# A change to a kernel

A Trainium2 kernel in raw Bass. Each change is traced through the code before it is run; then its result is given, and at the end why.

## The inputs

From the reference program:

~~~python
kernel_name = 'mk_cond_seq_d2_seqx_r4_b43e31'
~~~

The reference program's inputs, by name, type and shape:

~~~text
x: float32 [32, 256, 256]
cond_1024: float32 [32, 256]
L0_cond_w_norm1: float32 [256]
L0_cond_t1_w1: float32 [256, 256]
L0_cond_t1_b1: float32 [256]
L0_cond_t1_w2: float32 [256, 512]
L0_cond_t1_b2: float32 [512]
L0_cond_w_norm2: float32 [256]
L0_cond_t2_w1: float32 [256, 256]
L0_cond_t2_b1: float32 [256]
L0_cond_t2_w2: float32 [256, 512]
L0_cond_t2_b2: float32 [512]
L0_cond_wq: float32 [256, 256]
L0_cond_bq: float32 [256]
L0_cond_wk: float32 [256, 256]
L0_cond_bk: float32 [256]
L0_cond_wv: float32 [256, 256]
L0_cond_bv: float32 [256]
L0_cond_wo: float32 [256, 256]
L0_cond_bo: float32 [256]
L0_cond_w_gate: float32 [256, 1024]
L0_cond_w_up: float32 [256, 1024]
L0_cond_w_down: float32 [1024, 256]
L1_cond_ln_g: float32 [256]
L1_cond_ln_b: float32 [256]
L1_cond_Wg: float32 [256, 256]
L1_cond_bg: float32 [256]
L1_cond_Wb: float32 [256, 256]
L1_cond_bb: float32 [256]
L1_cond_Wqkv: float32 [768, 256]
L1_cond_bqkv: float32 [768]
L1_cond_Wp: float32 [256, 256]
L1_cond_bp: float32 [256]
L1_cond_W1: float32 [1024, 256]
L1_cond_b1: float32 [1024]
L1_cond_W2: float32 [256, 1024]
L1_cond_b2: float32 [256]
~~~

## The kernel

This version passes the check below. Parts that the changes do not touch are left out, as marked.

~~~python
from contextlib import ExitStack
import numpy as np
import concourse.bass as bass
from concourse import mybir
ALU = mybir.AluOpType
ACT = mybir.ActivationFunctionType
AX_X = mybir.AxisListType.X
F32 = mybir.dt.float32
F32R = mybir.dt.float32r
P = 128
B = 32
S = 256
D = 256
# ... lines 14 to 16 left out
KT = D // P
TT = S // P
# ... lines 19 to 21 left out
HALF = SLOTS // 2
# ... lines 23 to 25 left out
RING = 3
# ... lines 27 to 46 left out
NVEC = 36
C_W1 = (0, 256)
C_W2 = (512, 1024)
C_GB = 1536
SMALL = 2048
class Events:
    def __init__(self, sem, layer):
# ... lines 54 to 73 left out
        self.msA = sem(f"msA{layer}")
        self.rstdA = sem(f"rstdA{layer}")
        self.scaledA = sem(f"scaledA{layer}")
        self.turnedA = sem(f"turnedA{layer}")
        self.affineA = sem(f"affineA{layer}")
        self.highA = sem(f"highA{layer}")
        self.lowA = sem(f"lowA{layer}")
# ... lines 81 to 116 left out
def build_program(nc, x, w_all, w_small, vecs, condT, rows, tables, out):
    mid = nc.dram_tensor("mid", (B, S, D), F32, kind="Internal").ap()
    gs_rows = nc.dram_tensor("gs_rows", (B, 2 * D), F32, kind="Internal").ap()
    with ExitStack() as ctx:
        def sb(name, shape, dt=F32):
            return ctx.enter_context(nc.sbuf_tensor(name, shape, dt))
        def sem(name):
            return ctx.enter_context(nc.semaphore(name))
        wh = [sb(f"wh{c}", [P, WCOLS], F32R) for c in range(4)]
        wl = [sb(f"wl{c}", [P, WCOLS], F32R) for c in range(4)]
        with nc.sbuf_tensor("stacks01", [P, RING - 1, SLOTS, 2, S], F32), \
             nc.sbuf_tensor("stage12", [P, 2, WCOLS], F32) as stage12:
            pass
        stack = sb("stack", [P, RING, SLOTS, 2, S], F32R)
        with nc.sbuf_tensor("stage0", [P, WCOLS], F32) as stage0:
            pass
        hid_h = sb("hid_h", [P, FT, S], F32R)
        with nc.sbuf_tensor("stage3", [P, WCOLS], F32) as stage3:
# ... lines 135 to 137 left out
        val = sb("val", [P, RING, TT, H, HD + 1])
        rope = sb("rope", [P, 2, S])
        x_in = sb("x_in", [P, TT, D])
        x_res = sb("x_res", [P, TT, D])
        x_mid = sb("x_mid", [P, TT, D])
        x_ffn = sb("x_ffn", [P, TT, D])
        xn = sb("xn", [P, TT, D])
        nf = sb("nf", [P, KT, S])
        nah, nal = sb("nah", [P, KT, S], F32R), sb("nal", [P, KT, S], F32R)
        nbh, nbl = sb("nbh", [P, KT, S], F32R), sb("nbl", [P, KT, S], F32R)
        qk = sb("qk", [P, KT, 2, S])
        qk_sw = sb("qk_sw", [P, 2, S])
        qk_hl = sb("qk_hl", [P, KT, 4, S], F32R)
        gated = sb("gated", [P, 2, 2, S])
        oT = sb("oT", [P, 4, S])
        ath, atl = sb("ath", [P, KT, S], F32R), sb("atl", [P, KT, S], F32R)
        mod = sb("mod", [P, 6, KT, B])
        vec = sb("vec", [P, NVEC])
        cond = sb("cond", [P, KT, B])
        hT = sb("hT", [P, KT, B])
        tmp_s = sb("tmp_s", [P, 4, B])
        ident = sb("ident", [P, P])
        attn = xn
        xnA = [x_in, qk_sw]
        obias = sb("obias", [2, 2, D], F32R)
        stage = [stage0[:, :], stage12[:, 0, :], stage12[:, 1, :], stage3[:, :]]
        stage2 = probs[:, 1, :, :, :].rearrange("p k j s -> p (k j s)")
        small = probs[:, :, :, :, :].rearrange("p g k j s -> p g (k j s)")
        bvb = oT[:, 0:2, 0:P]
        bo_row = oT[0:1, 2:4, :]
        mod_part = x_res[:, 0, 0:4 * B]
# ... lines 169 to 171 left out
        ones = sb("ones", [P, S])
# ... lines 173 to 176 left out
        mv = [sb("mva", [P, TT, 2]), sb("mvb", [P, TT, 2])]
        ms = [sb("msa", [P, TT]), sb("msb", [P, TT])]
        rstd = [sb("rstda", [P, TT]), sb("rstdb", [P, TT])]
        mhalf = sb("mhalf", [P, TT])
        zero = sb("zero", [P, TT])
        turn_mark = sb("turn_mark", [P, 1])
        rc = sb("rc", [P, TT, H])
        x_outs = [x_ffn, gated[:, 1]]
        swaps = [qk_sw[:, :, :], gated[:, 1]]
        gs = gated[:, 0]
        bank = [ctx.enter_context(nc.psum_tensor(f"bank{k}", [P, 512], F32)) for k in range(8)]
# ... lines 188 to 193 stand in the diff
        consts = sem("consts")
        presets = sem("presets")
        ones_in = sem("ones_in")
        ones_in_last = sem("ones_in_last")
        split_h = [sem(f"split_h{c}") for c in range(4)]
        split_l = [sem(f"split_l{c}") for c in range(4)]
        split2_h, split2_l = sem("split2_h"), sem("split2_l")
        z_made, gb_made, mod_made = sem("z_made"), sem("gb_made"), sem("mod_made")
        z_taken, z_exp = sem("z_taken"), sem("z_exp")
        hidden = sem("hidden")
        mods = sem("mods")
        mods1 = sem("mods1")
        gs_turned, gs_copied, gs_stored = sem("gs_turned"), sem("gs_copied"), sem("gs_stored")
# ... lines 207 to 210 left out
        ev = [Events(sem, 0), Events(sem, 1)]
# ... lines 212 to 225 left out
        def ring_uses(L):
            n = ev[L]
            if L == 0:
                uses = [("out", -2, n.res_added, 1, 1), ("d0", -3, n.ffn_added0, 1, 1), ("q0", 1, n.qk_biased, 4, 2),
# ... lines 230 to 233 left out
                        ("U1", -2, n.multed, 4, 2), ("TA", 2, n.affineA, 2, 2), ("G2", -2, n.gelued, 4, 3), ("U2", -2, n.multed, 4, 3),
                        ("oT", -1, n.a_low, 1, 1), ("G3", -2, n.gelued, 4, 4), ("U3", -2, n.multed, 4, 4)]
            else:
                uses = [("o0", -2, n.o_normed, 2, 1), ("o1", -2, n.o_normed, 2, 2), ("q0", 1, n.qk_biased, 4, 2),
                        ("oT", -2, n.a_low, 1, 1), ("q1", 1, n.qk_biased, 4, 4), ("out", -2, n.res_added, 1, 1),
                        ("mA", 0, n.m_taken, 2, 1), ("TA", 2, n.affineA, 2, 2), ("V", 1, n.v_taken, 1, 1),
# ... lines 240 to 253 left out
        def wait_dense(eng, L, i, name):
            if is_last_ffn(L, i, name):
                k = LAST_FFN.index(name)
                if k >= 2:
                    wait(eng, (ev[0].multed if k % 2 else ev[0].gelued), B - 1, PAIRS, k // 2)
# ... lines 259 to 262 left out
            for back in range(1, 2 * n):
                k = u - 3 * back
                it, slot = k // n, k % n
                _, off, s, per, c = uses[slot]
# ... lines 267 to 274 left out
        def rope_slots(i, stage):
            if isinstance(i, int) and 0 <= i < 2:
                return ((9, 11), (12, 14), (13, 15))[stage]
            return ((6, 8), (9, 12), (10, 13))[stage]
        def peeled(step, first, last):
            for i in range(first, last):
                step(i, i % RING)
        def looped(eng, step):
            with eng.Fori(FIRST_LOOPED, LAST_LOOPED - RING + 1, RING) as r:
                for j in range(RING):
                    step(r + j, (FIRST_LOOPED + j) % RING)
        block = ctx.enter_context(nc.Block())
        @block.tensor
        def _(pe):
            mm = nc.tensor.matmul
            def exact(o, pairs, start=True, stop=True):
                n = len(pairs)
                for k, ((ah, al), (bh, bl)) in enumerate(pairs):
                    mm(o, ah, bh, start=start and k == 0, stop=False, skip_group_check=True)
                    mm(o, al, bh, start=False, stop=False, skip_group_check=True)
                    last = mm(o, ah, bl, start=False, stop=stop and k == n - 1, skip_group_check=True)
                return last
            def turn(o, a):
                return mm(o, a, ident[:, :], start=True, stop=True, is_transpose=True)
# ... lines 299 to 305 stand in the diff
            def net_out(net):
                pe.wait_ge(hidden, net + 1)
                for m in range(4):
                    for k in range(KT):
                        last = mm(bank[2][:, (4 * net + m) * B:(4 * net + m + 1) * B],
                                  small[:, k, C_W2[net] + m * P:C_W2[net] + (m + 1) * P], hT[:, k, :],
                                  start=k == 0, stop=k == KT - 1)
                last.then_inc(mod_made, 1)
            def bias_row(L, weights):
                o = row_bank[L]
                pe.wait_ge(spread_done, L + 1)
                for k in range(KT):
                    mm(o, bvb[:, k, :], weights[:, k * 1024 + 768:(k + 1) * 1024], start=k == 0, stop=False)
                mm(o, ones[0:1, 0:P], bo_row[0:1, L, :], start=False, stop=True).then_inc(row_made, 1)
            def layer(L):
                n = ev[L]
                def w(hl, k, a, b):
                    return hl[:, k * 1024 + a:k * 1024 + b]
                def scores(b, r, h):
# ... lines 325 to 330 left out
                    for q in range(TT):
                        last = mm(s_bank[h % 2][:, q * S:(q + 1) * S], stack[p0:p0 + ROWS, r, sl, 0, q * P:(q + 1) * P],
                                  stack[p0:p0 + ROWS, r, sl, 1, :], start=True, stop=True)
                    last.then_inc(n.s_made, 1)
                def scores_t(b, r, h):
# ... lines 336 to 341 left out
                    for k in range(TT):
                        last = mm(t_bank[h % 2][:, k * S:(k + 1) * S], stack[p0:p0 + ROWS + 1, r, sl, 1, k * P:(k + 1) * P],
                                  stack[p0:p0 + ROWS + 1, r, sl, 0, :], start=True, stop=True)
                    last.then_inc(n.t_made, 1)
                def pv(b, r, g):
# ... lines 347 to 350 left out
                    for k in range(TT):
                        for j in range(4):
                            last = mm(o_bank[32 * j:32 * j + HD + 1, 0:S], val[:, r, k, 4 * g + j, :],
                                      probs[:, g % 2, k, j, :], start=k == 0, stop=k == TT - 1, skip_group_check=True)
                    last.then_inc(n.pv_made, 1)
                def o_turn(i, m, b, tt):
# ... lines 357 to 359 left out
                    for g in range(4):
                        last = turn(o[:, g * P:(g + 1) * P], oT[:, g, tt * P:(tt + 1) * P])
                    last.then_inc(n.o_turned, 1)
                def x_turn(i, m, b, name, src, ready, per, made):
# ... lines 364 to 366 left out
                    for t in range(KT):
                        for tt in range(TT):
                            last = turn(o[:, t * S + tt * P:t * S + (tt + 1) * P], src[:, tt, t * P:(t + 1) * P])
                    last.then_inc(made, 1)
                def project_qk(i, m, b, t, q):
                    o = dense(L, i, m, f"q{t}")
                    if q == 0:
                        if t == 0:
                            wait(pe, n.highA, b, 1, 1)
                            wait(pe, n.lowA, b, 1, 1)
                        wait_dense(pe, L, i, f"q{t}")
                    c = (2 * t + q) * P
                    last = exact(o[:, q * S:(q + 1) * S], [((w(wh[0], k, c, c + P), w(wl[0], k, c, c + P)),
                                                           (nah[:, k, :], nal[:, k, :])) for k in range(KT)])
                    if q == 1:
                        last.then_inc(n.qk_made, 1)
                def project_v(i, m, b, tt):
# ... lines 384 to 387 left out
                    last = exact(o[:, tt * D:(tt + 1) * D], [((nah[:, k, c], nal[:, k, c]),
                                                             (w(wh[0], k, 512, 768), w(wl[0], k, 512, 768))) for k in range(KT)])
# ... lines 390 to 405 left out
                def max_turn(i, m, b, half):
                    name = "m" + "AB"[half]
                    o = dense(L, i, m, name)
                    wait(pe, n.maxed, b, H, 8 * half + 8)
# ... lines 410 to 447 left out
                def dense_work(i, m, h):
# ... lines 449 to 463 left out
                    else:
# ... lines 465 to 476 left out
                        if h == 12 and act_of(i + 2):
                            x_turn(i, m, i + 2, "TA", xnA[L], n.scaledA, TT, n.turnedA)
                        if h in (13, 15) and act_of(i + 1):
                            project_v(i, m, i + 1, h // 15)
                def first_part(i, m, woven=None):
                    r_s, r_t = m, (m - 1) % RING
# ... lines 483 to 492 left out
                def second_part(i, m):
                    r_t = (m - 1) % RING
# ... lines 495 to 502 left out
                    if L == 0:
# ... lines 504 to 507 left out
                        ffn_up(i, m, 1)
                        if act_of(i + 2):
                            x_turn(i, m, i + 2, "TA", xnA[L], n.scaledA, TT, n.turnedA)
                        ffn_pair(i, m, 2)
                        if act_of(i - 1):
                            x_turn(i, m, i - 1, "oT", attn, n.o_normed, TT, n.a_turned)
                        ffn_pair(i, m, 3)
                def step(i, m, woven=None):
                    first_part(i, m, woven)
                    second_part(i, m)
                return step, first_part, second_part, dense_work, ffn_gate, ffn_up, ffn_out
            (step0, first_part0, second_part0, _, ffn_gate, ffn_up, ffn_out) = layer(0)
# ... lines 520 to 547 stand in the diff
            peeled(step[0], 1, 2)
            for c in range(1, 4):
                pe.wait_ge(split_h[c], 1)
                pe.wait_ge(split_l[c], 1)
            peeled(step[0], 2, FIRST_LOOPED)
            pe.wait_ge(ones_in_last, 16 * 2)
            looped(pe, step[0])
            peeled(step[0], LAST_LOOPED, B)
            def first_input(h):
                if h == 12:
                    pe.wait_ge(ev[0].ffn_added1, B - 2)
                dense_work1(-2, 1, h)
            first_part0(B, B % RING, first_input)
            pe.wait_ge(ev[1].affineA, 2)
            second_part0(B, B % RING)
            first_part0(B + 1, (B + 1) % RING)
            pe.wait_ge(staged2, 32)
            bias_row(1, stage2)
            ffn_gate(B + 1, 0, 0)
            ffn_up(B + 1, 0, 0)
            pe.wait_ge(ev[0].affineB, 2 * B)
            pe.wait_ge(ev[0].ffn_added0, B - 1)
            pe.wait_ge(ev[0].ffn_added1, B - 1)
# ... lines 571 to 586 left out
            pe.wait_ge(ev[0].ffn_added0, B)
            pe.wait_ge(ev[0].ffn_added1, B)
# ... lines 589 to 592 left out
        def _(dve):
# ... lines 594 to 599 left out
            V.memset(ones[:, :], 1.0).then_inc(consts, 1)
# ... lines 601 to 603 left out
            V.memset(o_bank[:, :], 0.0).then_inc(presets, 1)
            V.memset(mx[:, :, :, :], 0.0).then_inc(presets, 1)
            dve.wait_ge(consts, 3)
            V.tensor_copy(ones_r[:, :], ones[0:2, 0:P]).then_inc(presets, 1)
            def net_hidden(net):
                dve.wait_ge(z_exp, net + 1)
                link(V.tensor_scalar(tmp_s[:, 2:4, :], tmp_s[:, 2:4, :], 1.0, None, ALU.add))
                link(V.reciprocal(tmp_s[:, 2:4, :], tmp_s[:, 2:4, :]))
                if net == 1:
                    dve.wait_ge(mod_made, 1)
                V.tensor_tensor(hT[:, :, :], tmp_s[:, 0:2, :], tmp_s[:, 2:4, :], ALU.mult).then_inc(hidden, 1)
            def net_mods(net):
                dve.wait_ge(mod_made, net + 1)
                for m in range(4):
                    last = V.tensor_scalar(mod_part[:, m * B:(m + 1) * B], bank[2][:, (4 * net + m) * B:(4 * net + m + 1) * B],
                                           vec[:, V_B2[net] + m:V_B2[net] + m + 1], None, ALU.add)
                link(last)
                for t in range(KT):
                    V.tensor_scalar(mod[:, 2 * net, t, :], mod_part[:, t * B:(t + 1) * B], 1.0,
                                    vec[:, V_W[net] + t:V_W[net] + t + 1], ALU.add, ALU.mult)
                    last = V.tensor_copy(mod[:, 2 * net + 1, t, :], mod_part[:, (2 + t) * B:(3 + t) * B])
                last.then_inc(mods1, 1)
                dve.wait_ge(mods1, net + 1)
            def spread(L):
                for k in range(KT):
                    last = V.tensor_scalar(bvb[:, k, :], ones[:, 0:P], vec[:, V_BV[L] + k:V_BV[L] + k + 1],
                                           1.0 if L == 0 else D ** -0.5, ALU.mult, ALU.mult)
                last.then_inc(spread_done, 1)
# ... lines 632 to 637 left out
            def layer(L):
                n = ev[L]
                def maxima(b, h):
                    half, sl, par = h // 8, (h // 2) % HALF, h % 2
# ... lines 642 to 646 left out
                def stats(b, which, src, made):
                    if which == 0:
                        wait(dve, n.x_loaded, b, 16, 16)
                        wait(dve, n.rstdA, b - 1, 1, 1)
                    else:
                        wait(dve, n.rstdB, b - 1, 1, 1)
                    for tt in range(TT):
                        V.bn_stats(st6[which][:, tt, :], src[:, tt, :]).then_inc(made, 1)
                    wait(dve, made, b, 6, 2)
                    V.memset(turn_mark[:, :], 0.0)
                    for tt in range(TT):
                        V.bn_aggr(mv[which][:, tt, :], st6[which][:, tt, :]).then_inc(made, 1)
                    wait(dve, made, b, 6, 4)
                    if L == 0:
                        V.tensor_tensor(ms[which][:, :], mv[which][:, :, 0], mv[which][:, :, 0], ALU.mult).then_inc(made, 1)
                        wait(dve, made, b, 6, 5)
                        V.scalar_tensor_tensor(out=ms[which][:, :], in0=ms[which][:, :], scalar=EPS, in1=mv[which][:, :, 1],
                                               op0=ALU.add, op1=ALU.add).then_inc(made, 1)
                    else:
                        V.tensor_scalar(ms[which][:, :], mv[which][:, :, 1], EPS, None, ALU.add).then_inc(made, 2)
                def scale_x(b, which, src, dst, ready, done):
                    wait(dve, ready, b, 1, 1)
                    for tt in range(TT):
                        if L == 0:
                            V.tensor_scalar(dst[:, tt, :], src[:, tt, :], rstd[which][:, tt:tt + 1], None,
                                            ALU.mult).then_inc(done, 1)
                        else:
                            V.tensor_scalar(dst[:, tt, :], src[:, tt, :], mv[which][:, tt, 0:1], rstd[which][:, tt:tt + 1],
                                            ALU.subtract, ALU.mult).then_inc(done, 1)
                def norm_high(b, hi, ready, high, used, last, per):
                    wait(dve, ready, b, 2, 2)
                    wait(dve, used, last, per, per)
                    V.tensor_copy(hi[:, :, :], nf[:, :, :]).then_inc(high, 1)
                def norm_low(b, hi, lo, high, low):
                    wait(dve, high, b, 1, 1)
                    V.tensor_tensor(lo[:, :, :], nf[:, :, :], hi[:, :, :].bitcast(F32), ALU.subtract).then_inc(low, 1)
# ... lines 683 to 721 left out
                def add_ffn(i, m, b, tt):
# ... lines 723 to 726 left out
                    V.tensor_tensor(x_ffn[:, tt, :], o[:, 0:D], x_ffn[:, tt, :], ALU.add).then_inc(n.ffn_added1 if tt else n.ffn_added0, 1)
                def gate_up(i, m, b, p):
# ... lines 729 to 733 left out
                def hid_lower(b, p):
# ... lines 735 to 738 left out
                def ffn_mult(i, m, p):
                    if act_of(i - 2):
                        gate_up(i, m, i - 2, p)
                        hid_lower(i - 2, p)
                def more_of_layer1(i, m, h):
                    if h == 1 and act_of(i - 2):
                        add_res(i, m, i - 2)
                        stats(i - 2, 1, x_mid, n.msB)
                    if h == 3 and act_of(i - 2):
                        wait(dve, n.a_turned, i - 2, 1, 1)
                        scale_x(i - 2, 1, x_mid, xn, n.rstdB, n.scaledB)
                    if h in (4, 11) and act_of(i - 3):
                        add_ffn(i, m, i - 3, h // 11)
                    if h in rope_slots(i, 0) and act_of(i + 1):
                        times_cos(i + 1, rope_slots(i, 0).index(h))
                    if h == 7 and act_of(i - 2):
                        norm_high(i - 2, nbh, n.affineB, n.highB, n.up_made, i - 3, PAIRS)
                        norm_low(i - 2, nbh, nbl, n.highB, n.lowB)
                    if h in rope_slots(i, 2) and act_of(i + 1):
                        qk_lower(i + 1, rope_slots(i, 2).index(h))
                def more_of_layer2(i, m, h):
# ... lines 760 to 765 left out
                    if h == 8 and act_of(i + 2):
                        stats(i + 2, 0, x_in, n.msA)
                    if h == 10 and act_of(i + 2):
                        wait(dve, n.turnedA, i + 1, 1, 1)
                        scale_x(i + 2, 0, x_in, xnA[L], n.rstdA, n.scaledA)
                    if h == 11 and act_of(i - 2):
                        add_res(i, m, i - 2)
                    if h == 12 and act_of(i - 2):
                        stats(i - 2, 1, x_mid, n.msB)
                    if h == 15 and act_of(i - 2):
                        wait(dve, n.finished, i - 3, 1, 1)
                        scale_x(i - 2, 1, x_mid, xn2, n.rstdB, n.scaledB)
                    if h == 15 and act_of(i + 2):
                        norm_low(i + 2, nah, nal, n.highA, n.lowA)
                def first_part(i, m, woven=None):
                    for h in range(H):
# ... lines 782 to 785 left out
                        else:
                            more_of_layer2(i, m, h)
                        if woven is not None:
                            woven(h)
                def second_part(i, m):
                    if L == 0:
                        if act_of(i + 2):
                            stats(i + 2, 0, x_in, n.msA)
                        ffn_mult(i, m, 0)
                        if act_of(i + 2):
                            scale_x(i + 2, 0, x_in, xnA[L], n.rstdA, n.scaledA)
                        if act_of(i - 1):
                            norm_o(i, m, i - 1, 0)
                            norm_o(i, m, i - 1, 1)
                        ffn_mult(i, m, 1)
                        if act_of(i - 2):
                            gate_up(i, m, i - 2, 2)
                        if act_of(i + 2):
                            norm_high(i + 2, nah, n.affineA, n.highA, n.v_made, i + 1, 1)
                            norm_low(i + 2, nah, nal, n.highA, n.lowA)
                        if act_of(i - 2):
                            hid_lower(i - 2, 2)
                        if act_of(i - 1):
                            attn_low(i, m, i - 1)
                        ffn_mult(i, m, 3)
# ... lines 811 to 832 stand in the diff
                V.tensor_scalar(mod[:, 4, t, :], mod_part[:, t * B:(t + 1) * B], vec[:, V_LNG + t:V_LNG + t + 1], None, ALU.mult)
                last = V.scalar_tensor_tensor(out=mod[:, 5, t, :], in0=mod_part[:, t * B:(t + 1) * B],
# ... lines 835 to 851 stand in the diff
            peeled(step[0], 1, FIRST_LOOPED)
            looped(dve, step[0])
            peeled(step[0], LAST_LOOPED, B)
            step0(B, B % RING, lambda h: more_of_layer2(-2, 1, h))
            dve.wait_ge(ev[0].o_turned, 2 * B)
            spread(1)
            first_part0(B + 1, (B + 1) % RING)
            dve.wait_ge(split2_h, 1)
            V.tensor_tensor(wl[0][:, :], stage2, wh[0][:, :].bitcast(F32), ALU.subtract).then_inc(split2_l, 1)
            gate_up(B + 1, 0, B - 1, 0)
            hid_lower(B - 1, 0)
            row_parts(1)
            peeled(step[1], -1, 0)
            def last_ffn(h):
                if h in (2, 6, 11):
                    gate_up(B + 1, 0, B - 1, (2, 6, 11).index(h) + 1)
                if h in (3, 7, 12):
                    hid_lower(B - 1, (3, 7, 12).index(h) + 1)
            step1(0, 0, last_ffn)
            add_ffn(B + 2, 0, B - 1, 0)
            add_ffn(B + 2, 0, B - 1, 1)
            peeled(step[1], 1, FIRST_LOOPED)
            looped(dve, step[1])
            peeled(step[1], LAST_LOOPED, LAST_ITERATION + 1)
        @block.scalar
        def _(act):
            A = nc.scalar.activation
            def net_exp(net):
                act.wait_ge(z_made, net + 1)
# ... lines 881 to 887 stand in the diff
            def high_weights(c):
                act.wait_ge(staged[c], 16)
                A(wh[c][:, :], stage[c], ACT.Copy).then_inc(split_h[c], 1)
            def layer(L):
                n = ev[L]
                def exps(b, h):
                    g, j = h // 4, h % 4
                    wait(act, n.t_made, b, H, h + 1)
                    if j == 0:
                        wait(act, n.pv_made, b, 4, g - 1)
                    A(probs[:, g % 2, :, j, :], t_bank[h % 2][:, :].rearrange("p (k q) -> p k q", k=TT), ACT.Exp,
                      scale=HD ** -0.5 if L == 0 else 1.0).then_inc(n.exped, 1)
                def take_o(b, g):
# ... lines 901 to 903 left out
                    A(oT[:, g, :], o_bank[:, 0:S], ACT.Copy).then_inc(n.o_taken, 1)
                def affine(i, m, b, name, which, made, done, free):
# ... lines 906 to 908 left out
                    for t in range(KT):
                        A(nf[:, t, :], o[:, t * S:(t + 1) * S], ACT.Identity, scale=mod[:, which, t, at(b)],
                          bias=mod[:, which + 1, t, at(b)]).then_inc(done, 1)
                def attn_high(i, m, b):
# ... lines 913 to 915 left out
                    A(ath[:, :, :], o[:, :].rearrange("p (t n) -> p t n", t=KT), ACT.Copy).then_inc(n.a_high, 1)
                def qk_bias(i, m, b, t):
# ... lines 918 to 922 left out
                    for q in range(2):
                        c = V_BQK[L] + 2 * t + q
                        A(qk[:, t, q, :], o[:, q * S:(q + 1) * S], ACT.Identity,
                          bias=vec[:, c:c + 1]).then_inc(n.qk_biased, 1)
                def qk_higher(b, t):
# ... lines 928 to 932 left out
                    A(qk_hl[:, t, 1:3, :], qk[:, t, :, :], ACT.Copy).then_inc(n.qk_high, 1)
                def take_m(i, m, b, half):
                    o = dense(L, i, m, "m" + "AB"[half])
                    wait(act, n.m_turned, b, 2, half + 1)
                    wait(act, n.rows0 if half == 0 else n.rows1, b - 1, 16, 16)
                    A(mxT[:, half, :], o[0:8, 0:S], ACT.Copy).then_inc(n.m_taken, 1)
                def take_v(i, m, b, r):
                    o = dense(L, i, m, "V")
                    wait(act, n.v_made, b, 1, 1)
                    wait(act, n.pv_made, b - RING, 4, 4)
                    A(val[:, r, :, :, 0:HD], o[:, :].rearrange("p (t h c) -> p t h c", t=TT, h=H),
                      ACT.Copy).then_inc(n.v_taken, 1)
                def gelu(i, m, b, p):
# ... lines 946 to 950 left out
                    A(gated[:, p % 2, :, :], o[:, :].rearrange("p (t n) -> p t n", t=2), ACT.Gelu).then_inc(n.gelued, 1)
                def hid_higher(b, p):
                    wait(act, n.multed, b, 4, p + 1)
                    wait(act, n.down_made, b - 1, 2, 2)
                    A(hid_h[:, 2 * p:2 * p + 2, :], gated[:, p % 2, :, :], ACT.Copy).then_inc(n.h_high, 1)
                def input_affine(i, m):
                    def free_a(b=i + 1):
                        wait(act, n.lowA, b, 1, 1)
                        if L == 0:
                            wait(act, n.lowB, b - 3, 1, 1)
                    affine(i, m, i + 2, "TA", 0 if L == 0 else 4, n.turnedA, n.affineA, free_a)
                def input_high(i):
                    wait(act, n.affineA, i + 2, 2, 2)
                    wait(act, n.v_made, i + 1, 1, 1)
                    A(nah[:, :, :], nf[:, :, :], ACT.Copy).then_inc(n.highA, 1)
                def more_of_layer1(i, m, h):
                    if h in (3, 5) and act_of(i + 1):
                        qk_bias(i, m, i + 1, h // 5)
                    if h == 6 and act_of(i - 2):
                        def free_b(b=i + 1):
                            wait(act, n.lowA, b, 1, 1)
# ... lines 972 to 976 left out
                    if h == 15 and act_of(i + 1):
                        take_v(i, m, i + 1, (m + 1) % RING)
                def more_of_layer2(i, m, h):
# ... lines 980 to 991 left out
                    if h == 15 and act_of(i + 1):
                        take_v(i, m, i + 1, (m + 1) % RING)
# ... lines 994 to 999 left out
                def first_part(i, m, woven=None):
                    for h in range(H):
# ... lines 1002 to 1007 left out
                        else:
                            more_of_layer2(i, m, h)
                        if woven is not None:
                            woven(h)
                def second_part(i, m):
# ... lines 1013 to 1024 left out
                        if act_of(i + 2):
                            input_affine(i, m)
                        ffn_gelu(i, m, 2)
                        if act_of(i - 1):
                            attn_high(i, m, i - 1)
                        ffn_high(i, 2)
                        ffn_gelu(i, m, 3)
                        ffn_high(i, 3)
                def step(i, m, woven=None):
                    first_part(i, m, woven)
                    second_part(i, m)
                return step, first_part, more_of_layer2, input_affine, gelu, hid_higher
# ... lines 1037 to 1054 stand in the diff
            act.wait_ge(mods1, 2)
            act.wait_ge(mods, 1)
            peeled(step[0], 2, FIRST_LOOPED)
            looped(act, step[0])
            peeled(step[0], LAST_LOOPED, B)
            def first_input(h):
                if h == 13:
                    act.wait_ge(ev[0].lowB, B - 1)
                more_of_layer2(-2, 1, h)
            step0(B, B % RING, first_input)
            act.wait_ge(staged2, 32)
            act.wait_ge(ev[0].out_made, B)
            A(wh[0][:, :], stage2, ACT.Copy).then_inc(split2_h, 1)
            act.wait_ge(ev[1].lowA, 1)
            first_part0(B + 1, (B + 1) % RING)
            gelu(B + 1, 0, B - 1, 0)
            hid_higher(B - 1, 0)
            act.wait_ge(ev[0].lowB, B)
# ... lines 1073 to 1083 left out
        def _(pool):
            G = nc.gpsimd
            G.memset(ident[:, :], 0.0).then_inc(consts, 1)
            pool.wait_ge(consts, 2)
            G.affine_select(out=ident[:, :], in_=ident[:, :], compare_op=ALU.not_equal, fill=1.0, base=0,
                            pattern=[[-1, P]], channel_multiplier=1).then_inc(consts, 1)
            pool.wait_ge(presets, 2)
            def low_weights(c):
                pool.wait_ge(staged[c], 16)
                pool.wait_ge(split_h[c], 1)
                G.tensor_tensor(wl[c][:, :], stage[c], wh[c][:, :].bitcast(F32), ALU.subtract).then_inc(split_l[c], 1)
            def layer(L):
                n = ev[L]
                def root(b, which, made, done, used, per):
                    wait(pool, made, b, 6, 6)
                    wait(pool, used, b - 1, per, per)
                    G.tensor_tensor(rstd[which][:, :], ms[which][:, :], mhalf[:, :], ALU.pow).then_inc(done, 1)
                def rope_sum(b, t):
                    wait(pool, n.swapped[t], b, 64, 64)
                    G.tensor_tensor(swaps[t], swaps[t], rope[:, 1:2, :].broadcast_to([P, 2, S]), ALU.mult).then_inc(n.sins, 1)
                    wait(pool, n.sins, b, 2, t + 1)
                    wait(pool, n.coss, b, 2, t + 1)
                    G.tensor_tensor(qk[:, t, :, :], qk[:, t, :, :], swaps[t], ALU.add).then_inc(n.roped, 1)
                def step(i, m, woven=None):
                    if L == 1 and act_of(i + 2):
                        root(i + 2, 0, n.msA, n.rstdA, n.scaledA, 2)
                    if act_of(i - 2):
                        root(i - 2, 1, n.msB, n.rstdB, n.scaledB, 2)
                        if L == 1:
                            wait(pool, n.gs_loaded, i - 2, 16, 16)
                            wait(pool, n.stored, i - 3, 16, 16)
                            G.tensor_tensor(x_outs[1], x_mid[:, :, :], gs[:, 1:2, :].broadcast_to([P, TT, D]),
                                            ALU.add).then_inc(n.shifted, 1)
                            wait(pool, n.scaledB, i - 2, 2, 2)
                            G.tensor_tensor(x_ffn[:, :, :], x_ffn[:, :, :], gs[:, 0:1, :].broadcast_to([P, TT, D]),
                                            ALU.mult).then_inc(n.scaled_row, 1)
                            wait(pool, n.scaled_row, i - 2, 1, 1)
                            wait(pool, n.shifted, i - 2, 1, 1)
                            G.tensor_tensor(x_outs[1], x_outs[1], x_ffn[:, :, :], ALU.add).then_inc(n.finished, 1)
                    if woven is not None:
                        woven()
                    if L == 0:
                        if act_of(i + 1):
                            rope_sum(i + 1, 0)
                            rope_sum(i + 1, 1)
                        if act_of(i + 2):
                            root(i + 2, 0, n.msA, n.rstdA, n.scaledA, 2)
                        if act_of(i - 2):
                            wait(pool, n.stored, i - 3, 16, 16)
                            wait(pool, n.res_added, i - 2, 1, 1)
                            G.tensor_tensor(x_ffn[:, :, :], x_mid[:, :, :], zero[:, :].unsqueeze(2).broadcast_to([P, TT, D]),
                                            ALU.add).then_inc(n.ffn_copied, 1)
                return step, root, rope_sum
            (step0, root0, rope_sum0), (step1, *_) = layer(0), layer(1)
# ... lines 1138 to 1140 left out
            pool.wait_ge(rest_in, 16 * 4)
# ... lines 1142 to 1149 left out
            step[0](B, B % RING, lambda: step[1](-2, 1))
# ... lines 1151 to 1155 left out
        def _(sp):
            def layer(L):
                n = ev[L]
                src = x if L == 0 else mid
                dst = mid if L == 0 else out
                def tokens(d, b):
                    return d[at(b), :, :].rearrange("a (t p) d -> p (a t) d", p=P)
                def load_x(b):
                    wait(sp, n.turnedA if L == 0 else n.scaledA, b - 1, 1 if L == 0 else 2, 1 if L == 0 else 2)
                    sp.dma_start(x_in[:, :, :], tokens(src, b)).then_inc(n.x_loaded, 16)
                def load_res(b):
                    wait(sp, n.res_added, b - 1, 1, 1)
                    sp.dma_start(x_res[:, :, :], tokens(src, b)).then_inc(n.res_loaded, 16)
                def load_gs(b):
                    wait(sp, n.finished, b - 1, 1, 1)
                    sp.dma_start(gs.rearrange("p a n -> p (a n)"),
                                 gs_rows[at(b), :].partition_broadcast(P)).then_inc(n.gs_loaded, 16)
                def swap(b, t):
                    wait(sp, n.qk_biased, b, 4, 2 * t + 2)
                    for q in range(4):
                        sp.dma_start(swaps[t][32 * q:32 * q + 32, :, :],
                                     qk[32 * (q ^ 1):32 * (q ^ 1) + 32, t, :, :]).then_inc(n.swapped[t], 16)
                def build_stack(b, r, t):
                    wait(sp, n.qk_low, b, 2, t + 1)
                    wait(sp, n.t_made, b - RING, H, H)
                    for par in range(2):
                        for piece, js in enumerate((slice(1, 3), slice(1, 4, 2), slice(0, 3, 2))):
                            p0 = 64 * par + HD * piece
                            sp.dma_start(stack[p0:p0 + HD, r, HALF * t:HALF * (t + 1), :, :].bitcast(F32),
                                         qk_hl[64 * par:64 * par + 64, t, js, :].bitcast(F32))\
                              .then_inc(n.stack0 if t == 0 else n.stack1, 16)
                def max_rows(b, r, half):
                    wait(sp, n.m_taken, b, 2, half + 1)
                    sp.dma_start(stack[ROWS:P:64, r, HALF * half:HALF * (half + 1), 0, :].bitcast(F32),
                                 mxT[:, half, :].bitcast(F32)).then_inc(n.rows0 if half == 0 else n.rows1, 16)
                def store(b):
                    wait(sp, n.ffn_added1 if L == 0 else n.finished, b, 1, 1)
                    sp.dma_start(tokens(dst, b), x_outs[L][:, :, :]).then_inc(n.stored, 16)
                def step(i, m):
                    if L == 0:
# ... lines 1196 to 1204 left out
                        if act_of(i + 1):
                            build_stack(i + 1, (m + 1) % RING, 0)
                        if act_of(i):
                            max_rows(i, m, 0)
                        if act_of(i + 1):
                            build_stack(i + 1, (m + 1) % RING, 1)
                    else:
# ... lines 1212 to 1217 left out
                        if act_of(i + 1):
                            build_stack(i + 1, (m + 1) % RING, 0)
                        if act_of(i):
                            max_rows(i, m, 0)
                        if act_of(i - 1):
                            load_res(i - 1)
                        if act_of(i + 1):
                            build_stack(i + 1, (m + 1) % RING, 1)
                    if act_of(i):
                        max_rows(i, m, 1)
                return step
            def ones_rows(r, done):
                for par in range(2):
                    p0 = 64 * par + ROWS
# ... lines 1232 to 1242 stand in the diff
                sp.dma_start(dst, src).then_inc(rest_in, 16)
            for c in range(1, 4):
                sp.dma_start(stage[c], w_all[c]).then_inc(staged[c], 16)
            sp.wait_ge(consts, 3)
            for r in range(RING - 1):
                ones_rows(r, ones_in)
            peeled(step[0], -1, 0)
            sp.wait_ge(gs_copied, 1)
            sp.dma_start(gs_rows, gs_part[0:B, :, :].rearrange("b t n -> b (t n)")).then_inc(gs_stored, 16)
            peeled(step[0], 0, 1)
            sp.wait_ge(split_l[1], 1)
            sp.wait_ge(split_l[2], 1)
            sp.wait_ge(row_split, 1)
            peeled(step[0], 1, 2)
            ones_rows(RING - 1, ones_in_last)
            peeled(step[0], 2, FIRST_LOOPED)
            looped(sp, step[0])
            peeled(step[0], LAST_LOOPED, B)
            sp.wait_ge(ev[0].turnedA, B)
            sp.wait_ge(ev[0].stored, 16 * (B - 3))
            peeled(step[1], -2, -1)
            peeled(step[0], B, B + 1)
            sp.wait_ge(ev[0].pv_made, 4 * B)
            sp.dma_start(stage2, w_all[4]).then_inc(staged2, 16)
            sp.wait_ge(ev[0].o_turned, 2 * B)
            sp.dma_start(bo_row, rows).then_inc(staged2, 16)
# ... lines 1269 to 1271 left out
            sp.wait_ge(ev[0].stored, 16 * B)
            peeled(step[1], 1, FIRST_LOOPED)
            looped(sp, step[1])
            peeled(step[1], LAST_LOOPED, LAST_ITERATION + 1)
            sp.wait_ge(ev[1].stored, 16 * B)
    return nc
def kernel(**inputs):
# ... lines 1279 to 1284 left out
    def attention(wq, wk, wv, wo):
        cols = [w[:, perm[t]] for t in range(KT) for w in (wq, wk)]
        return tiles(np.concatenate(cols + [wv, wo], axis=1)).reshape(P, WCOLS)
    qkv = g["L1_cond_Wqkv"].reshape(H, HD, 3, D)
    q1, k1, v1 = (qkv[:, :, j].reshape(D, D).T for j in range(3))
# ... lines 1290 to 1296 left out
    w_small = tiles(np.concatenate([g["L0_cond_t1_w1"], g["L0_cond_t2_w1"], g["L0_cond_t1_w2"], g["L0_cond_t2_w2"],
                                    g["L1_cond_Wg"].T, g["L1_cond_Wb"].T], axis=1))
    bqkv = g["L1_cond_bqkv"].reshape(H, HD, 3)
    bq1, bk1, bv1 = (bqkv[:, :, j].reshape(D) for j in range(3))
    vecs = []
    for bq, bk in ((g["L0_cond_bq"], g["L0_cond_bk"]), (bq1, bk1)):
        vecs += [b[perm[t]] for t in range(KT) for b in (bq, bk)]
    for name in (g["L0_cond_bv"], bv1, g["L0_cond_w_norm1"], g["L0_cond_w_norm2"], g["L0_cond_t1_b1"], g["L0_cond_t2_b1"],
                 g["L0_cond_t1_b2"], g["L0_cond_t2_b2"], g["L1_cond_ln_g"], g["L1_cond_ln_b"], g["L1_cond_bg"],
                 g["L1_cond_bb"]):
        vecs += list(name.reshape(-1, P))
    arrays = {
        "x": g["x"],
        "w_all": w_all,
        "w_small": w_small,
        "vecs": np.stack(vecs, axis=1),
        "condT": tiles(g["cond_1024"].T),
# ... lines 1314 to 1322 left out
    args.append(nc.dram_tensor("out_0", (B, S, D), F32, kind="ExternalOutput").ap())
# ... lines 1324 to 1326 left out
~~~

## The check

Each version is built for the chip and then run in the instruction-level simulator with its race detector on. The run must end, and the outputs must be finite and agree with the reference within bounds. A version can fail by a data race, a semaphore race, a deadlock, NaN or inf, wrong values, a read of memory that it has not written, or a refusal by the build. The simulator fills memory that was never written with NaN and refuses most reads of bytes that still belong to an earlier tile. The race detector takes semaphore waits and drains, with what follows from them, as order. Queue order serves between TensorE's matmuls and transposes, except in the row-tile case below; on another engine it does not order a compute instruction's write after an earlier compute instruction's read, whatever the distance. It also counts as data races, when nothing orders them, two engines on one PSUM bank and 32-partition quadrant, reads included; two matmuls from different row tiles of one tiling mode into one bank and quadrant; and two Pool instructions in which different Q7 cores both read or both write the same 16 partitions, the cores being counted from each operand's start partition. A wait on an engine's compute instruction covers its earlier compute instructions. Most reads of SBUF or PSUM bytes last written under another tensor's name are refused, padding included.

## Change 1, to the kernel above

~~~diff
--- before.py
+++ after.py
@@ -188,6 +188,7 @@
         row_bank = [bank[2][:, D:2 * D], bank[1][:, 0:D]]
         s_bank, t_bank, o_bank, d_bank = bank[0:2], bank[2:4], bank[4], bank[5:8]
         first_in = sem("first_in")
+        second_in = sem("second_in")
         rest_in = sem("rest_in")
         staged = [sem(f"chunk{c}_in") for c in range(4)]
         staged2 = sem("staged2")
@@ -299,7 +300,7 @@
             def net_in(net):
                 for m in range(KT):
                     for k in range(KT):
-                        last = mm(bank[0][:, (net * 2 + m) * B:(net * 2 + m + 1) * B],
+                        last = mm(bank[3][:, (net * 2 + m) * B:(net * 2 + m + 1) * B],
                                   small[:, k, C_W1[net] + m * P:C_W1[net] + (m + 1) * P], cond[:, k, :],
                                   start=k == 0, stop=k == KT - 1)
                 last.then_inc(z_made, 1)
@@ -520,28 +521,34 @@
             (step1, _, _, dense_work1, *_) = layer(1)
             step = [step0, step1]
             pe.wait_ge(consts, 3)
-            pe.wait_ge(first_in, 16 * 4)
+            pe.wait_ge(first_in, 16 * 3)
             net_in(0)
+            peeled(step[0], -2, -1)
+            pe.wait_ge(second_in, 16)
             net_out(0)
-            pe.wait_ge(rest_in, 16 * 4)
-            net_in(1)
-            for m in range(4):
-                for k in range(KT):
-                    last = mm(bank[1][:, m * B:(m + 1) * B], small[:, k, C_GB + m * P:C_GB + (m + 1) * P], cond[:, k, :],
-                              start=k == 0, stop=k == KT - 1)
-            last.then_inc(gb_made, 1)
-            peeled(step[0], -2, -1)
             pe.wait_ge(split_h[0], 1)
             pe.wait_ge(split_l[0], 1)
             peeled(step[0], -1, 0)
-            net_out(1)
-            pe.wait_ge(mods, 1)
-            for k in range(4):
-                last = turn(bank[3][0:B, k * P:(k + 1) * P], mod[:, 4 + k // 2, k % 2, :])
-            last.then_inc(gs_turned, 1)
-            bias_row(0, stage[0])
-            peeled(step[0], 0, 1)
+            pe.wait_ge(rest_in, 16 * 4)
+            net_in(1)
             pe.wait_ge(presets, 6)
+            for m in range(4):
+                for k in range(KT):
+                    last = mm(o_bank[:, m * B:(m + 1) * B], small[:, k, C_GB + m * P:C_GB + (m + 1) * P], cond[:, k, :],
+                              start=k == 0, stop=k == KT - 1)
+            last.then_inc(gb_made, 1)
+            def rest_of_setup(h):
+                if h == 1:
+                    net_out(1)
+                if h == 4:
+                    pe.wait_ge(mods, 1)
+                    for k in range(4):
+                        last = turn(bank[3][0:B, k * P:(k + 1) * P], mod[:, 4 + k // 2, k % 2, :])
+                    last.then_inc(gs_turned, 1)
+                if h == 7:
+                    pe.wait_ge(mods1, 2)
+                    bias_row(0, stage[0])
+            step0(0, 0, rest_of_setup)
             pe.wait_ge(ones_in, 16 * 2 * (RING - 1))
             pe.wait_ge(gs_copied, 1)
             pe.wait_ge(row_split, 1)
@@ -811,22 +818,30 @@
                 def step(i, m, woven=None):
                     first_part(i, m, woven)
                     second_part(i, m)
-                return step, first_part, second_part, more_of_layer2, gate_up, hid_lower, add_ffn
-            (step0, first_part0, second_part0, _, gate_up, hid_lower, add_ffn) = layer(0)
+                return step, first_part, second_part, more_of_layer2, gate_up, hid_lower, add_ffn, stats, scale_x, norm_low
+            (step0, first_part0, second_part0, _, gate_up, hid_lower, add_ffn, stats, scale_x, norm_low) = layer(0)
             (step1, _, _, more_of_layer2, *_) = layer(1)
             step = [step0, step1]
-            dve.wait_ge(first_in, 16 * 4)
+            stats(0, 0, x_in, ev[0].msA)
+            scale_x(0, 0, x_in, xnA[0], ev[0].rstdA, ev[0].scaledA)
+            dve.wait_ge(first_in, 16 * 3)
             net_hidden(0)
             dve.wait_ge(staged[0], 16)
             dve.wait_ge(split_h[0], 1)
             V.tensor_tensor(wl[0][:, :], stage[0], wh[0][:, :].bitcast(F32), ALU.subtract).then_inc(split_l[0], 1)
             net_mods(0)
-            peeled(step[0], -2, -1)
+            dve.wait_ge(ev[0].affineA, 2)
+            V.tensor_copy(nah[:, :, :], nf[:, :, :]).then_inc(ev[0].highA, 1)
+            norm_low(0, nah, nal, ev[0].highA, ev[0].lowA)
+            second_part0(-1, (-1) % RING)
+            dve.wait_ge(rest_in, 16 * 4)
+            first_part0(-1, (-1) % RING)
             net_hidden(1)
+            spread(0)
             dve.wait_ge(gb_made, 1)
             for m in range(4):
                 col = (V_BG if m < 2 else V_BB) + m % 2
-                last = V.tensor_scalar(mod_part[:, m * B:(m + 1) * B], bank[1][:, m * B:(m + 1) * B],
+                last = V.tensor_scalar(mod_part[:, m * B:(m + 1) * B], o_bank[:, m * B:(m + 1) * B],
                                        vec[:, col:col + 1], None, ALU.add)
             link(last)
             for t in range(KT):
@@ -835,17 +850,14 @@
                                               scalar=vec[:, V_LNB + t:V_LNB + t + 1],
                                               in1=mod_part[:, (2 + t) * B:(3 + t) * B], op0=ALU.mult, op1=ALU.add)
             last.then_inc(mods, 1)
-            spread(0)
-            second_part0(-1, (-1) % RING)
-            dve.wait_ge(rest_in, 16 * 4)
-            first_part0(-1, (-1) % RING)
             def rest_of_setup(h):
-                if h == 1:
+                if h == 3:
                     net_mods(1)
+                if h == 6:
                     dve.wait_ge(gs_turned, 1)
                     V.tensor_copy(gs_part[0:B, :, :],
                                   bank[3][0:B, :].rearrange("b (t n) -> b t n", t=TT)).then_inc(gs_copied, 1)
-                if h == 8:
+                if h == 10:
                     dve.wait_ge(gs_stored, 16)
                     row_parts(0)
             step0(0, 0, rest_of_setup)
@@ -881,7 +893,7 @@
                 if net == 1:
                     act.wait_ge(hidden, 1)
                 for m in range(KT):
-                    A(tmp_s[:, m, :], bank[0][:, (net * 2 + m) * B:(net * 2 + m + 1) * B], ACT.Identity,
+                    A(tmp_s[:, m, :], bank[3][:, (net * 2 + m) * B:(net * 2 + m + 1) * B], ACT.Identity,
                       bias=vec[:, V_B1[net] + m:V_B1[net] + m + 1]).then_inc(z_taken, 1)
                 act.wait_ge(z_taken, 2 * net + 2)
                 A(tmp_s[:, 2:4, :], tmp_s[:, 0:2, :], ACT.Exp, scale=-1.0).then_inc(z_exp, 1)
@@ -1037,18 +1049,20 @@
             (step0, first_part0, _, input_affine0, gelu, hid_higher) = layer(0)
             (step1, _, more_of_layer2, *_) = layer(1)
             step = [step0, step1]
-            act.wait_ge(first_in, 16 * 4)
+            act.wait_ge(consts, 3)
+            A(tmp_s[:, 2, :], ones[:, 0:B], ACT.Exp)
+            act.wait_ge(first_in, 16 * 3)
             net_exp(0)
             high_weights(0)
             act.wait_ge(mods1, 1)
             peeled(step[0], -2, -1)
-            net_exp(1)
             high_weights(1)
             act.wait_ge(presets, 6)
             def second_input(h):
                 if h == 6:
                     input_affine0(-1, (-1) % RING)
             first_part0(-1, (-1) % RING, second_input)
+            net_exp(1)
             high_weights(2)
             high_weights(3)
             peeled(step[0], 0, 2)
@@ -1232,11 +1246,10 @@
                     sp.dma_start(stack[p0:p0 + 1, r, :, 1, :].bitcast(F32), ones[0:SLOTS, :]).then_inc(done, 16)
             step = [layer(0), layer(1)]
             half = 1024
-            for dst, src in ((vec[:, :], vecs), (cond[:, :, :], condT),
-                             (small[:, :, 0:D], w_small[:, :, 0:D]),
-                             (small[:, :, 2 * D:4 * D], w_small[:, :, 2 * D:4 * D])):
+            for dst, src in ((vec[:, :], vecs), (cond[:, :, :], condT), (small[:, :, 0:D], w_small[:, :, 0:D])):
                 sp.dma_start(dst, src).then_inc(first_in, 16)
             peeled(step[0], -2, -1)
+            sp.dma_start(small[:, :, 2 * D:half], w_small[:, :, 2 * D:half]).then_inc(second_in, 16)
             sp.dma_start(stage[0], w_all[0]).then_inc(staged[0], 16)
             for dst, src in ((small[:, :, D:2 * D], w_small[:, :, D:2 * D]), (small[:, :, half:], w_small[:, :, half:]),
                              (rope[:, :, :], tables), (bo_row, rows)):
~~~

### Trace

1. Hunks in order.
- New semaphore `second_in`.
- `net_in` moves from bank 0 to bank 3.
- PE: `first_in` is 48. Step -2 precedes `net_out(0)`. `net_in(1)` and gb follow step -1, and gb goes to `o_bank` (bank 4) after `presets` 6. `net_out(1)`, the gs turns and `bias_row(0)` are woven into step 0 at h = 1, 4, 7.
- DVE: `stats(0)` and `scale_x(0)` come first, then net 0, an explicit high/low of input 0, second and first part of -1, `net_hidden(1)`, `spread(0)`, gb. Woven work sits at h = 3, 6, 10.
- ACT: a dummy Exp into `tmp_s[:, 2, :]`, reads from bank 3, and `net_exp(1)` after first part -1.
- SP: three `first_in` DMAs. Columns 512:1024 of `small` go on `second_in` after step -2.

2. Do the weights arrive before use? Net 0 reads `small` 0:256 (`first_in`, 3 × 16 = 48), and W2 reads 512:1024. `2 * D:half` is 512:1024, and `pe.wait_ge(second_in, 16)` precedes `net_out(0)`. Net 1 (256:512, 1024:1536) and gb (1536:2048) follow `rest_in` 64. `vec` and `cond` are within the 48. Covered.

3. Can startup lock? SP issues x(0) after three unblocked DMAs. DVE `stats(0)` waits `x_loaded` 16; Pool's root answers `msA`; DVE `scale_x(0)` gives `scaledA` 2; PE, after `net_in(0)`, runs step -2 and turns input 0. None of this needs `second_in`, so even if SP's step -2 asked for `turnedA`, it would be met. Pool's opening lines after the layer definitions are left out; ACT already needed `turnedA(0)` before `high_weights(1)`, so root(0) cannot stand behind `low_weights(1)`. Then z_made 1, z_exp 1, hidden 1, mod_made 1, mods1 1, ACT affine(0), `affineA` 2, DVE high and low. That equals what `norm_high(0)` waited for; its `used` term is for batch -1.

4. Step -1. PE projects q, k, v of batch 0 and turns input 1. DVE keeps second part before first part, as removed and re-added, with `rest_in` 64 between them for `rope`. ACT's first part needs only PE step -1, Pool, SP and DVE. `net_exp(1)` then waits z_made 2, which PE gives after `rest_in`, with no ACT work of later rank needed. DVE's `net_hidden(1)` waits z_exp 2. The chain is acyclic.

5. `presets` 6 on PE now precedes gb. Could an increment depend on gb? Some incrementing lines are left out. ACT waits the same 6 before first part -1, and PE's step 0 scores need ACT's q/k from there, so the six do not hang on anything in step 0. Nothing printed ties them to gb.

6. Woven step 0. PE h=1 waits hidden 2, issued by DVE before its step 0. PE h=4 waits mods 1, also before. DVE h=3 waits mod_made 2, from PE h=1. DVE h=6 waits gs_turned from PE h=4. PE h=7 waits mods1 2, from DVE h=3, and spread_done 1. SP waits gs_copied (DVE h=6) before its step 0; do DVE h ≤ 6 or PE h ≤ 4 need SP's step 0? For i = 0 `rope_slots` gives cos at 9, 11 and lower at 13, 15, while batch 0's stacks come from SP step -1. DVE h=10 then waits gs_stored, which SP posts unblocked, and the row from PE h=7. No cycle.

7. Bank 3. ACT reads net 0 columns 0:64; PE's `net_in(1)` writes 64:128 after `net_out(0)` waited hidden 1, which follows z_exp 1. The gs turns write the whole row after hidden 2, hence after ACT's second read. DVE's copy ends at gs_copied, which PE waits before step 1 brings `scores_t` to bank 3.

8. Bank 2. `net_out(1)` follows hidden 2, issued after DVE's `mods1` 1 self-wait, so reads of columns 0:128 are over. `bias_row(0)` writes 256:512 of the same bank, of which DVE's `net_mods(1)` reads 128:256; the new `pe.wait_ge(mods1, 2)` orders the two. The row's reader is closed by row_split 1.

9. Banks 0 and 1 now have scores alone in step 0, and dense work uses banks 5 to 7. In bank 4 the DVE memset is covered by presets 6. DVE's gb read precedes `mods`, which PE waits at h=4, well before `pv`. The four gb groups run one after another in disjoint columns, so a later start flag clears only bits of finished sums.

10. Does gb spoil the zeros in `o_bank`? `pv` writes `32 * j:32 * j + HD + 1`, 17 rows per quadrant with HD = D/H = 16. Rows 17 to 31 now hold finite gb values in columns 0:128. `take_o` copies them and the transposes move them to columns 32j+17 and up. `start=k == 0` overwrites the wanted rows. `norm_o`'s lines are left out; the 17-column layout puts values and sum outside that padding. The values stay finite, so no NaN spreads.

11. `mod_part` on DVE: gb's readers, then `net_mods(1)` writes it, and DVE queue order gives no write-after-read. No own wait on `mods` is printed. Between them stand maxima 0 to 3. The scores' wait lines are left out, but with two s banks score 2 must follow maximum 0, a DVE instruction after gb. The wait for score 2 therefore covers gb's reads. Net 0's readers are covered by the mods1 self-wait.

12. Dummy Exp: `ones` is covered by consts 3, and `tmp_s` has no earlier reader. The later `A(tmp_s[:, 2:4, :])` overwrites it after `act.wait_ge(z_taken, 2)`, a wait on ACT's later instructions, which covers the dummy. Fp32 SBUF operands are legal.

13. `hT` rewrite: mod_made 1. `bvb` and `bo_row` in `oT`: ACT's first `take_o` needs `pv` of step 1, behind `bias_row`. `small` in `probs`: first Exp into it needs t_made of step 1. `stage[0]` lies under `hid_h`, first written for batch 0 in step 2. `x_res`: if loaded in SP step 0 or later, that follows gs_copied, after `net_mods(1)`.

14. `gs_part`'s definition is left out; its copy moves from h=1 to 6 and its release from 8 to 10. No printed line shows another user. The ten-name unpack matches the return. One more semaphore is added; the total cannot be formed from the printed lines.

15. No fault is found. The riskiest access is `bias_row(0)` in bank 2 beside DVE's read, closed by `pe.wait_ge(mods1, 2)`; next is `mod_part`, closed through the score waits. The forecast is a pass, with residual doubt in the unseen `gs_part` and score waits.

Verdict before the run: it passes the check (chance of passing: 82 in 100).

### Result

The version passed the check.

## Why change 1 passed

A near version failed with a data race:

~~~text
PsumBankConflict: PSUM bank conflict (core 0): Activation READ(bank3) and the earlier PE WRITE(bank3) both use PSUM bank 3, partitions 0-31, and nothing orders them: the earlier instruction is PE instruction #68 and engine Activation is only synchronized with PE instructions through #60.
Prior Instruction I-132 :  PE Matmult out=[dt.float32@bank3_set+224:[[512, 128], [1, 32]]] in=[dt.float32@cond_set+32:[[64, 128], [1, 32]], dt.float32@probs_set+3968:[[4096, 128], [1, 128]]] start_tensor_calc=False stop_tensor_calc=True tile_size=(128, 128) tile_position=(0, 0)  update:S[gb_made]++1
[cut]
~~~

From that version to this one:

~~~diff
--- before.py
+++ after.py
@@ -532,7 +532,8 @@
             pe.wait_ge(rest_in, 16 * 4)
             net_in(1)
+            pe.wait_ge(presets, 6)
             for m in range(4):
                 for k in range(KT):
-                    last = mm(bank[3][:, (4 + m) * B:(5 + m) * B], small[:, k, C_GB + m * P:C_GB + (m + 1) * P], cond[:, k, :],
+                    last = mm(o_bank[:, m * B:(m + 1) * B], small[:, k, C_GB + m * P:C_GB + (m + 1) * P], cond[:, k, :],
                               start=k == 0, stop=k == KT - 1)
             last.then_inc(gb_made, 1)
@@ -546,7 +547,7 @@
                     last.then_inc(gs_turned, 1)
                 if h == 7:
+                    pe.wait_ge(mods1, 2)
                     bias_row(0, stage[0])
             step0(0, 0, rest_of_setup)
-            pe.wait_ge(presets, 6)
             pe.wait_ge(ones_in, 16 * 2 * (RING - 1))
             pe.wait_ge(gs_copied, 1)
@@ -841,5 +842,5 @@
             for m in range(4):
                 col = (V_BG if m < 2 else V_BB) + m % 2
-                last = V.tensor_scalar(mod_part[:, m * B:(m + 1) * B], bank[3][:, (4 + m) * B:(5 + m) * B],
+                last = V.tensor_scalar(mod_part[:, m * B:(m + 1) * B], o_bank[:, m * B:(m + 1) * B],
                                        vec[:, col:col + 1], None, ALU.add)
             link(last)
~~~

The easiest place to break is the bank that the gb products write, since they can run beside ACT's reads of net 1. PE issues `net_in(1)`, whose `last.then_inc(z_made, 1)` releases ACT's `act.wait_ge(z_made, net + 1)`, and then issues the gb matmuls with no wait on those reads between (`pe.wait_ge(presets, 6)` concerns the presets only). ACT's reads of bank 3 for net 1 can therefore run beside them.

The near version wrote gb to `bank[3][:, (4 + m) * B:(5 + m) * B]`, columns 128 to 255. Its message names the last of them, PE #68 at offset 224 with `update:S[gb_made]++1`, against an Activation read synchronized only through #60. The columns are disjoint, but the checker's rule goes by bank and 32-partition quadrant. The PSUM skill page states the same rule for the chip and measures collisions at disjoint columns.

Here gb goes to `o_bank`. Its DVE memset is ordered by the earlier `pe.wait_ge(presets, 6)`, and its DVE reader by `dve.wait_ge(gb_made, 1)`. PE next writes bank 3 in the gs turns, after `pe.wait_ge(hidden, net + 1)` with value 2. `hidden` follows `z_exp` 2, so ACT's reads are over.

`pe.wait_ge(mods1, 2)` likewise orders `bias_row(0)` in bank 2 after the reads of `net_mods(1)`. No run isolates that line.

The trace in hindsight. The forecast was right. Steps 7 and 9 decided it: after `net_in(1)`, bank 3 is written again only after `hidden` 2, and gb in bank 4 has its memset, reader and later writers ordered. Step 15 ranked the bank 2 overlap first, while the near run broke on bank 3; both are closed in the code. Steps 11 (score waits), 13 (first Exp into `probs`, first `take_o`), 10 (`norm_o`) and 14 (`gs_part`) leaned on left-out lines. The pass settles, for the simulator, the doubts over `mod_part`, `gs_part`, `presets` and the padding rows of `o_bank`.

To carry over. When setup matmuls move to another PSUM bank or later in PE's order, list every engine still reading that bank in the same quadrants, whatever the columns. Check that its reads finish before the next PE write there, since the semaphore that released the reader covers only the matmuls issued up to its increment.
